# A change to a kernel

A Trainium2 kernel in raw Bass. Each change is traced through the code before it is run; then its result is given, and at the end why.

## The reference

~~~python
import numpy as np
import jax
import jax.numpy as jnp
def _softmax(x, axis=-1):
    return jax.nn.softmax(x, axis=axis)
def _gelu(x):
    return jax.nn.gelu(x, approximate=True)
def _silu(x):
    return jax.nn.silu(x)
def _sigmoid(x):
    return jax.nn.sigmoid(x)
def _layernorm(x, axis=-1, eps=1e-05):
    m = jnp.mean(x, axis=axis, keepdims=True)
    v = jnp.var(x, axis=axis, keepdims=True)
    return (x - m) / jnp.sqrt(v + eps)
def _scatter_add(tgt, idx, src, axis=0):
    return tgt.at[idx].add(src)
def _segment_sum(src, seg, n):
    return jax.ops.segment_sum(src, seg, n)
kernel_name = 'mk_seq_postln_d1_jaxref_r8_12b81b'
def setup_inputs(seed: int=0):
    np.random.seed(seed)
    _w = jnp.asarray
    def _L0_attn_setup():
        import jax, jax.numpy as jnp
        import numpy as np
        _J6 = jnp.array([[0, 0, 0, 0, 0, 1], [0, 0, 0, 0, -1, 0], [0, 0, 0, 1, 0, 0], [0, 0, 1, 0, 0, 0], [0, -1, 0, 0, 0, 0], [1, 0, 0, 0, 0, 0]], dtype=jnp.float32)
        _PAIRS = [(0, 1), (0, 2), (0, 3), (1, 2), (1, 3), (2, 3)]
        _H = 16
        _SCALE = 6.0 ** (-0.5)
        def _plucker_lines(p1, p2):
            parts = [p1[..., i] * p2[..., j] - p1[..., j] * p2[..., i] for i, j in _PAIRS]
            lines = jnp.stack(parts, axis=-1)
            n = jnp.linalg.norm(lines, axis=-1, keepdims=True)
            return lines / jnp.maximum(n, 1e-12)
        key = jax.random.key(seed)
        ks = jax.random.split(key, 9)
        B, T, D, H = (2, 256, 128, _H)
        std = 0.02
        return {'x': jax.random.normal(ks[0], (B, T, D), jnp.float32), 'W1_q': jax.random.normal(ks[1], (4 * H, 2 * D), jnp.float32) * std, 'W2_q': jax.random.normal(ks[2], (4 * H, 2 * D), jnp.float32) * std, 'W1_k': jax.random.normal(ks[3], (4 * H, D), jnp.float32) * std, 'W2_k': jax.random.normal(ks[4], (4 * H, D), jnp.float32) * std, 'Wv': jax.random.normal(ks[5], (D, D), jnp.float32) * std, 'bv': jnp.zeros((D,), jnp.float32), 'Wo': jax.random.normal(ks[6], (D, D), jnp.float32) * std, 'bo': jnp.zeros((D,), jnp.float32)}
    _L0_attn_in = _L0_attn_setup()
    def _L0_ffn_setup():
        import jax, jax.numpy as jnp
        import numpy as np
        B, S, H, I, E_ROUTED, TOP_K = (8, 256, 128, 256, 8, 2)
        def _expert(x, Wg, Wu, Wd):
            return jax.nn.silu(x @ Wg.T) * (x @ Wu.T) @ Wd.T
        key = jax.random.key(seed)
        ks = jax.random.split(key, 9)
        s = 0.02
        return {'x': jax.random.normal(ks[0], (B, S, H), dtype=jnp.float32), 'Wg_s': jax.random.normal(ks[1], (I, H), dtype=jnp.float32) * s, 'Wu_s': jax.random.normal(ks[2], (I, H), dtype=jnp.float32) * s, 'Wd_s': jax.random.normal(ks[3], (H, I), dtype=jnp.float32) * s, 'Wg': jax.random.normal(ks[4], (E_ROUTED, I, H), dtype=jnp.float32) * s, 'Wu': jax.random.normal(ks[5], (E_ROUTED, I, H), dtype=jnp.float32) * s, 'Wd': jax.random.normal(ks[6], (E_ROUTED, H, I), dtype=jnp.float32) * s, 'Wr': jax.random.normal(ks[7], (E_ROUTED, H), dtype=jnp.float32) * s, 'rb': jnp.zeros((E_ROUTED,), dtype=jnp.float32)}
    _L0_ffn_in = _L0_ffn_setup()
    _d = {'L0_attn_x': _L0_attn_in['x'], 'L0_attn_W1_q': _L0_attn_in['W1_q'], 'L0_attn_W2_q': _L0_attn_in['W2_q'], 'L0_attn_W1_k': _L0_attn_in['W1_k'], 'L0_attn_W2_k': _L0_attn_in['W2_k'], 'L0_attn_Wv': _L0_attn_in['Wv'], 'L0_attn_bv': _L0_attn_in['bv'], 'L0_attn_Wo': _L0_attn_in['Wo'], 'L0_attn_bo': _L0_attn_in['bo'], 'L0_ffn_Wg_s': _L0_ffn_in['Wg_s'], 'L0_ffn_Wu_s': _L0_ffn_in['Wu_s'], 'L0_ffn_Wd_s': _L0_ffn_in['Wd_s'], 'L0_ffn_Wg': _L0_ffn_in['Wg'], 'L0_ffn_Wu': _L0_ffn_in['Wu'], 'L0_ffn_Wd': _L0_ffn_in['Wd'], 'L0_ffn_Wr': _L0_ffn_in['Wr'], 'L0_ffn_rb': _L0_ffn_in['rb']}
    _x0 = _d['L0_attn_x']
    _d['L0_attn_x'] = jax.random.normal(jax.random.fold_in(jax.random.key(seed), 1), (16, 512, 128), dtype=_x0.dtype)
    del _x0
    return _d
def reference(L0_attn_x, L0_attn_W1_q, L0_attn_W2_q, L0_attn_W1_k, L0_attn_W2_k, L0_attn_Wv, L0_attn_bv, L0_attn_Wo, L0_attn_bo, L0_ffn_Wg_s, L0_ffn_Wu_s, L0_ffn_Wd_s, L0_ffn_Wg, L0_ffn_Wu, L0_ffn_Wd, L0_ffn_Wr, L0_ffn_rb):
    def _L0_attn_ref(x, W1_q, W2_q, W1_k, W2_k, Wv, bv, Wo, bo):
        import jax, jax.numpy as jnp
        import numpy as np
        _J6 = jnp.array([[0, 0, 0, 0, 0, 1], [0, 0, 0, 0, -1, 0], [0, 0, 0, 1, 0, 0], [0, 0, 1, 0, 0, 0], [0, -1, 0, 0, 0, 0], [1, 0, 0, 0, 0, 0]], dtype=jnp.float32)
        _PAIRS = [(0, 1), (0, 2), (0, 3), (1, 2), (1, 3), (2, 3)]
        _H = 16
        _SCALE = 6.0 ** (-0.5)
        def _plucker_lines(p1, p2):
            parts = [p1[..., i] * p2[..., j] - p1[..., j] * p2[..., i] for i, j in _PAIRS]
            lines = jnp.stack(parts, axis=-1)
            n = jnp.linalg.norm(lines, axis=-1, keepdims=True)
            return lines / jnp.maximum(n, 1e-12)
        B, T, D = x.shape
        H = _H
        dh = D // H
        x_prev = jnp.pad(x[:, :-1, :], ((0, 0), (1, 0), (0, 0)))
        bg = jnp.concatenate([x, x_prev], axis=-1)
        q1 = (bg @ W1_q.T).reshape(B, T, H, 4)
        q2 = (bg @ W2_q.T).reshape(B, T, H, 4)
        k1 = (x @ W1_k.T).reshape(B, T, H, 4)
        k2 = (x @ W2_k.T).reshape(B, T, H, 4)
        q = _plucker_lines(q1, q2).transpose(0, 2, 1, 3)
        k = _plucker_lines(k1, k2).transpose(0, 2, 1, 3)
        Jk = k @ _J6.T
        logits = jnp.einsum('bhtc,bhsc->bhts', q, Jk) * _SCALE
        causal = jnp.tril(jnp.ones((T, T), dtype=bool))
        logits = jnp.where(causal[None, None], logits, -jnp.inf)
        attn = jax.nn.softmax(logits, axis=-1)
        v = (x @ Wv.T + bv).reshape(B, T, H, dh).transpose(0, 2, 1, 3)
        o = jnp.einsum('bhts,bhsd->bhtd', attn, v)
        o = o.transpose(0, 2, 1, 3).reshape(B, T, D)
        return o @ Wo.T + bo
    def _L0_ffn_ref(x, Wg_s, Wu_s, Wd_s, Wg, Wu, Wd, Wr, rb):
        import jax, jax.numpy as jnp
        import numpy as np
        B, S, H, I, E_ROUTED, TOP_K = (8, 256, 128, 256, 8, 2)
        def _expert(x, Wg, Wu, Wd):
            return jax.nn.silu(x @ Wg.T) * (x @ Wu.T) @ Wd.T
        shared = _expert(x, Wg_s, Wu_s, Wd_s)
        logits = jnp.einsum('bsh,eh->bse', x, Wr) + rb
        probs = jax.nn.sigmoid(logits)
        scores, idx = jax.lax.top_k(probs, TOP_K)
        cw = (jax.nn.one_hot(idx, E_ROUTED, dtype=x.dtype) * scores[..., None]).sum(-2)
        out = shared
        for e in range(E_ROUTED):
            out = out + cw[..., e:e + 1] * _expert(x, Wg[e], Wu[e], Wd[e])
        return out
    x = L0_attn_x
    x = _layernorm(x + _L0_attn_ref(x, L0_attn_W1_q, L0_attn_W2_q, L0_attn_W1_k, L0_attn_W2_k, L0_attn_Wv, L0_attn_bv, L0_attn_Wo, L0_attn_bo), axis=-1)
    x = _layernorm(x + _L0_ffn_ref(x, L0_ffn_Wg_s, L0_ffn_Wu_s, L0_ffn_Wd_s, L0_ffn_Wg, L0_ffn_Wu, L0_ffn_Wd, L0_ffn_Wr, L0_ffn_rb), axis=-1)
    return x
_drawn_inputs = setup_inputs
def setup_inputs(seed=0):
    import zlib
    import numpy as np
    out = dict(_drawn_inputs(seed))
    spreads = {'L0_attn_bv': (0.0, 0.352), 'L0_attn_bo': (0.0, 0.1), 'L0_ffn_rb': (0.0, 0.8)}
    factors = {'L0_attn_W1_q': 8.0,
     'L0_attn_W2_q': 8.0,
     'L0_attn_W1_k': 8.0,
     'L0_attn_W2_k': 8.0,
     'L0_attn_Wv': 8.0,
     'L0_ffn_Wg_s': 6.799,
     'L0_ffn_Wu_s': 6.698,
     'L0_ffn_Wd_s': 6.644,
     'L0_ffn_Wg': 8.0,
     'L0_ffn_Wu': 8.0,
     'L0_ffn_Wd': 8.0,
     'L0_ffn_Wr': 8.0}
    for name, (base, spread) in spreads.items():
        noise = np.random.default_rng([zlib.crc32(name.encode()), seed]).standard_normal(out[name].shape)
        drawn = base * np.exp(spread * noise) if base else spread * noise
        out[name] = jnp.asarray(drawn.astype(out[name].dtype))
    for name, factor in factors.items():
        out[name] = (out[name] * factor).astype(out[name].dtype)
    return out
~~~

## The kernel

This version passes the check below. Parts that the changes do not touch are left out, as marked.

~~~python
import concourse.bass as bass
from concourse import mybir
from contextlib import ExitStack
FP32 = mybir.dt.float32
FP16 = mybir.dt.float16
I32 = mybir.dt.int32
ALU = mybir.AluOpType
ACT = mybir.ActivationFunctionType
AX = mybir.AxisListType
P = 128
T = 512
NT = T // P
H = 16
DH = P // H
HP = H // 4
LINE = 6
FEAT = 32
HH = 2 * H
SPLIT_UP = 1024.0
SCALE = 6.0 ** -0.5
NE = 8
FF = 256
EPS = 1e-5
UP = 64.0
H_UP = 8.0
ROW = P + 2
UNIT = 2 * P
CHUNK = 1024
NCHUNK = 5
PIECES = {
# ... lines 31 to 36 left out
BANK_MATE = {(1, 2): (0, 2), (3, 2): (2, 2)}
SQUARES = {
# ... lines 39 to 48 left out
def block_program(nc, x, W1_q, W2_q, W1_k, W2_k, Wv, bv, Wo, bo, Wg_s, Wu_s, Wd_s, Wg, Wu, Wd, Wr, rb, out):
    NB = x.shape[0]
    ctx = ExitStack()
    with ctx:
        def sb(name, shape, dt=FP32):
            return ctx.enter_context(nc.sbuf_tensor(name, shape, dt))
        def pb(name, shape, dt=FP32):
            return ctx.enter_context(nc.psum_tensor(name, shape, dt))
        def sem(name):
            return ctx.enter_context(nc.semaphore(name))
        phase1 = ExitStack()
        def sb1(name, shape, dt=FP32):
            return phase1.enter_context(nc.sbuf_tensor(name, shape, dt))
# ... lines 62 to 116 left out
        NTOK = NB * T
        CAP = NTOK + UNIT
        TAIL = NE * CAP
        x1_dram = nc.dram_tensor("x1_scratch", (NB, T, P), FP32).ap()
        x1T_dram = nc.dram_tensor("x1T_scratch", (NB, P, 2, T), FP16).ap()
        rows_dram = nc.dram_tensor("rows_scratch", (TAIL + UNIT, ROW), FP32).ap()
        z_dram = nc.dram_tensor("z_scratch", (2 * NTOK, P), FP32).ap()
        S = [pb(f"S{i}", [P, CHUNK]) for i in range(2)]
        O = [pb(f"O{i}", [P, T]) for i in range(2)]
        W0 = pb("W0", [P, T])
        W1 = pb("W1", [P, T])
        W = [W0, W1]
# ... lines 129 to 155 left out
        CONSTS = 11 + NE
        PEEL = 4
        def over_batches(eng, body):
            body(0, 0, True, False)
            for b in range(1, PEEL):
                body(b, b % 2, False, False)
            with eng.Fori(PEEL // 2, NB // 2 - 1) as i:
                body(2 * i, 0, False, False)
                body(2 * i + 1, 1, False, False)
            body(NB - 2, 0, False, False)
            body(NB - 1, 1, False, True)
        def routes(b):
            return not (isinstance(b, int) and b < 2)
        def products(dst, many, one):
            d = dst[:, :, :].rearrange("p (s h) l -> p s h l", s=2)
            q_many, k_many = (p12[:, many, s].rearrange("p t h c -> p (t h) c") for s in range(2))
            q_one, k_one = (p12[:, one, s].rearrange("p t h c -> p (t h) c") for s in range(2))
            for i, l0, n in ((0, 0, 3), (1, 3, 2), (2, 5, 1)):
                yield d[:, 0, :, l0:l0 + n], q_many[:, :, i + 1:4], spread(q_one[:, :, i:i + 1], 2, n)
            for j, l0, n in ((1, 0, 1), (2, 1, 2), (3, 3, 3)):
                yield d[:, 1, :, l0:l0 + n], spread(k_many[:, :, j:j + 1], 2, n), k_one[:, :, 0:n]
# ... lines 177 to 185 left out
            def body(b, par, first, last):
                if routes(b):
                    store_x1(b - 2, par)
                    store_x1T(b - 2, par)
# ... lines 190 to 206 left out
        def _(pool):
# ... lines 208 to 241 left out
            def dispatch(c, par, tiles):
                if tiles[0] == 0:
                    pool.wait_ge(rows_ready, c + 1)
                    pool.sem_inc(parted, 1)
                for t in tiles:
                    for k in range(2):
                        pool.indirect_dma_start(
                            out=rows_dram, in_=xrow[:, par, t, k, :], in_offset=None,
                            out_offset=bass.IndirectOffsetOnAxis(ap=slot_i[:, par, k, t:t + 1], axis=0),
                            bounds_check=TAIL - 1, oob_is_err=False).then_inc(rows_out[par], 16)
            def line_products(c):
                pool.wait_ge(proj_read, NT * (c + 1))
                pool.wait_ge(prodB_read, c)
                for dst, many, one in products(prodB, 0, 1):
                    pool.tensor_tensor(dst, many, one, ALU.mult).then_inc(prodB_done, 1)
            def inv_std(c):
                pool.wait_ge(var_done, c + 1)
                pool.tensor_tensor(rstd[:, :], vareps[:, :], minus_half[:, :], ALU.pow).then_inc(rstd_done, 1)
            def mask(b, g, chunks=range(NCHUNK)):
                for c in chunks:
                    pool.wait_ge(s_exp, NCHUNK * HP * b + NCHUNK * g + c + 1)
                    pool.sem_inc(parted, 1)
                    for col, n, step in SQUARES[c]:
                        v = probs[:, g % 2, c, col:col + (n - 1) * step + P] if step == P or n == 1 else None
                        if v is None:
                            v = probs[:, g % 2, c, col:col + n * step].rearrange("p (n k) -> p n k", n=n)[:, :, 0:P]
                        else:
                            v = v.rearrange("p (n k) -> p n k", n=n)
                        pool.affine_select(out=v, in_=v, compare_op=ALU.is_ge, fill=0.0, base=0,
                                           pattern=[[0, n], [1, P]], channel_multiplier=-1).then_inc(masked, 1)
            line_products(0)
            def body(b, par, first, last):
                sends = not (isinstance(b, int) and b < 3)
                mask(b, 0)
                if sends:
                    dispatch(b - 3, 1 - par, (0,))
                mask(b, 1, (0, 1))
                if not last:
                    line_products(b + 1)
                mask(b, 1, (2, 3, 4))
                if sends:
                    dispatch(b - 3, 1 - par, (1,))
                mask(b, 2, (0, 1))
                if sends:
                    dispatch(b - 3, 1 - par, (2,))
                mask(b, 2, (2, 3, 4))
                mask(b, 3, (0, 1))
                if sends:
                    dispatch(b - 3, 1 - par, (3,))
                mask(b, 3, (2, 3, 4))
                if not first:
                    inv_std(b - 1)
            over_batches(pool, body)
            dispatch(NB - 3, 1, range(NT))
            inv_std(NB - 1)
            dispatch(NB - 2, 0, range(NT))
            dispatch(NB - 1, 1, range(NT))
            for par in range(2):
                pool.wait_ge(rows_out[par], 2 * NT * 16 * NB // 2 + 16)
        NMASK = sum(len(v) for v in SQUARES.values())
        NPROD = 6
        @block.tensor
        def _(pe):
# ... lines 305 to 310 left out
            def transpose_x(c, par):
                pe.wait_ge(xin_in[par], 16 * (c // 2 + 1) if isinstance(c, int) else 16 * ((c - par) // 2 + 1))
                for t in range(NT):
                    mm = pe.transpose(W0[:, t * P:(t + 1) * P], x_in[:, par, t, :], ident[:, :])
                mm.then_inc(xT_full, 1)
            def project(c, t):
                w = W[(t + 1) % 2]
                if t == 0:
                    pe.wait_ge(xT_read, c + 1)
                if t >= 2:
                    pe.wait_ge(proj_read, NT * c + t - 1)
                pe.matmul(w[:, 0:3 * P], xT[:, 1 + t * P:1 + (t + 1) * P], w_allT[:, :], start=True, stop=False,
                          skip_group_check=True)
                pe.matmul(w[:, 0:2 * P].rearrange("p (a n) -> p a n", a=2)[:, :, 0:H * 4], xT[:, t * P:(t + 1) * P],
                          w_prevT[:, :].rearrange("p (a n) -> p a n", a=2), start=False, stop=True,
                          skip_group_check=True)\
                    .then_inc(proj_full, 1)
            def transpose_feat(c, g):
                w = W[(g + 1) % 2][:, :].bitcast(FP16).rearrange("p (s n) -> p s n", s=2)
                if g == 0:
                    pe.wait_ge(feat_done, c + 1)
                else:
                    pe.wait_ge(featT_read, HP * c + g - 1)
                for s in range(2):
                    for t in range(NT):
                        first = s * NT * H + t * H + 4 * g
                        mm = pe.transpose(w[:, s, t * P:(t + 1) * P],
                                          feat[:, first:first + 4, :].rearrange("p h f -> p (h f)"), ident16[:, :])
                mm.then_inc(featT_full, 1)
            MATES = len(BANK_MATE)
# ... lines 341 to 361 left out
            def weigh(b, par, g, blocks):
# ... lines 363 to 373 left out
                if blocks[-1] == NT - 1:
                    mm.then_inc(pv_done, 1)
            def transpose_out(c, t, after):
                if t == 0:
                    if isinstance(c, int) and c == NB - 1:
                        pe.wait_ge(rank_read, c)
                    pe.wait_ge(o_read, HP * (c + 1))
                    if after:
                        pe.wait_ge(proj_read, NT * (c + 3))
                    else:
                        pe.wait_ge(y_read, c)
                elif t > 1:
                    pe.wait_ge(outT_read, NT * c + t - 1)
                for g in range(HP):
                    mm = pe.transpose(W[(t + 1) % 2][:, g * P:(g + 1) * P], oT_raw[:, g, t * P:(t + 1) * P], ident[:, :])
                mm.then_inc(outT_full, 1)
            def transpose_o(c):
                pe.wait_ge(outT_read, NT * (c + 1))
                for t in range(NT):
                    mm = pe.transpose(W0[:, t * P:(t + 1) * P], o_tok[:, t, :], ident[:, :])
                mm.then_inc(oT_full, 1)
            def project_out(c):
                pe.wait_ge(oT_read, c + 1)
                for t in range(NT):
                    mm = pe.matmul(W0[:, t * P:(t + 1) * P], oT[:, t * P:(t + 1) * P], w_oT[:, :], start=True, stop=True)
                mm.then_inc(y_full, 1)
# ... lines 400 to 405 left out
            for t in range(NT):
                project(0, t)
            pe.wait_ge(proj_read, NT)
            for g in range(HP):
                transpose_feat(0, g)
            def transpose_x1(c, par):
                pe.wait_ge(split_done, c + 1)
                pe.wait_ge(rank_read, c + 1)
                if not (isinstance(c, int) and c == NB - 1):
                    pe.wait_ge(outT_read, NT * (c + 1) + 3)
                halves = xrow[:, par, :, 0, 0:P].bitcast(FP16)
                w = W1[:, :].bitcast(FP16).rearrange("p (s n) -> p s n", s=2)
                for s in range(2):
                    for t in range(NT):
                        mm = pe.transpose(w[:, s, t * P:(t + 1) * P], halves[:, t, s * P:(s + 1) * P], ident16[:, :])
                mm.then_inc(x1T_full, 1)
            def router(c, par):
                pe.wait_ge(x1T_read, c + 1)
                for t in range(NT):
                    for n, (a, w) in enumerate(((0, 0), (0, 1), (1, 0))):
                        mm = pe.matmul(W1[:, t * NE:(t + 1) * NE], x1T[:, par, a, t * P:(t + 1) * P], wr_T[:, w, :],
                                       start=(n == 0), stop=(n == 2))
                mm.then_inc(logit_full, 1)
            def ranks(c):
                pe.wait_ge(picks_done, c + 1)
                pe.matmul(W1[:, 0:NT * NE], tri[:, :], picks[:, :, :].rearrange("p t e -> p (t e)"), start=True,
                          stop=False, skip_group_check=True)
                for t in range(NT):
                    n = NT - t
                    src = spread(picks[:, t:t + 1, :], 1, n)
                    mm = pe.matmul(W1[:, (t + 1) * NE:(NT + 1) * NE].rearrange("p (n e) -> p n e", n=n), ones16[:, :],
                                   src, start=False, stop=(t == NT - 1), skip_group_check=True)
                mm.then_inc(rank_full, 1)
            def body(b, par, first, last):
                def logits(g, c):
                    scores(b, par, g, (c,))
                logits(0, 0)
                if not first:
                    weigh(b - 1, 1 - par, 3, (0,))
                logits(0, 1)
                if not first:
                    weigh(b - 1, 1 - par, 3, (1, 2, 3))
                if not last:
                    pe.wait_ge(featT_read, HP * (b + 1))
                    transpose_x(b + 1, 1 - par)
                logits(0, 2)
                if routes(b):
                    pe.wait_ge(rank_read, b - 1)
                if not last:
                    project(b + 1, 0)
                logits(0, 3)
                if not last:
                    project(b + 1, 1)
                logits(0, 4)
                if not last:
                    project(b + 1, 2)
                logits(1, 0)
                weigh(b, par, 0, (0,))
                logits(1, 1)
                weigh(b, par, 0, (1, 2, 3))
                if not last:
                    project(b + 1, 3)
                logits(1, 2)
                if not first:
                    transpose_out(b - 1, 0, not last)
                    transpose_out(b - 1, 1, not last)
                logits(1, 3)
                if not first:
                    transpose_out(b - 1, 2, not last)
                    transpose_out(b - 1, 3, not last)
                logits(1, 4)
                if routes(b):
                    transpose_x1(b - 2, par)
                logits(2, 0)
                weigh(b, par, 1, (0,))
                logits(2, 1)
                weigh(b, par, 1, (1, 2, 3))
                logits(2, 2)
                if not first:
                    transpose_o(b - 1)
                logits(2, 3)
                if routes(b):
                    router(b - 2, par)
                if not first:
                    project_out(b - 1)
                logits(2, 4)
                logits(3, 0)
                weigh(b, par, 2, (0,))
                logits(3, 1)
                weigh(b, par, 2, (1, 2, 3))
                if routes(b):
                    pe.wait_ge(logit_read, b - 1)
                if not last:
                    if not first:
                        pe.wait_ge(y_read, b)
                    else:
                        pe.wait_ge(proj_read, 2 * NT)
                for g in range(3):
                    if not last:
                        transpose_feat(b + 1, g)
                    logits(3, 2 + g)
                if not last:
                    transpose_feat(b + 1, 3)
                if routes(b):
                    if not last:
                        pe.wait_ge(featT_read, HP * (b + 1) + 3)
                    ranks(b - 2)
            over_batches(pe, body)
            weigh(NB - 1, 1, 3, (0, 1, 2, 3))
            for t in range(NT):
                transpose_out(NB - 1, t, False)
            transpose_o(NB - 1)
            project_out(NB - 1)
            for c in (NB - 2, NB - 1):
                transpose_x1(c, c % 2)
                router(c, c % 2)
                ranks(c)
        @block.scalar
        def _(act):
            def copy_projection(c, par, t):
                act.wait_ge(proj_full, NT * c + t + 1)
                if t == 0:
                    act.wait_ge(prodB_done, NPROD * c)
                    act.wait_ge(prodB_read, c)
                    if not (isinstance(c, int) and c < 2):
                        act.wait_ge(pv_done, HP * (c - 1))
                act.copy(p12[:, :, :, t].rearrange("p a s h c -> p (a s) (h c)"),
                         W[(t + 1) % 2][:, 0:2 * P].rearrange("p (a n) -> p a n", a=4))
                act.copy(v_aug[:, par, t, :, 0:DH], W[(t + 1) % 2][:, 2 * P:3 * P].rearrange("p (h d) -> p h d", d=DH))\
                    .then_inc(proj_read, 1)
            def exps(b, g, chunks):
                for c in chunks:
                    n = HP * b + g
                    act.wait_ge(s_full, NCHUNK * n + c + 1)
                    if c == 0 and not (isinstance(n, int) and n < 2):
                        act.wait_ge(pv_done, n - 1)
                    act.activation(probs[:, g % 2, c, :], S[(g + c) % 2][:, :], ACT.Exp,
                                   scale=-SCALE / SPLIT_UP ** 2).then_inc(s_exp, 1)
            def copy_out(b, g):
                act.wait_ge(pv_done, HP * b + g + 1)
                if g == 0:
                    act.wait_ge(outT_full, NT * b)
                act.copy(oT_raw[:, g, :], O[g % 2][:, :]).then_inc(o_read, 1)
            def copy_oT(c):
                act.wait_ge(oT_full, c + 1)
                act.copy(oT[:, :], W0[:, :]).then_inc(oT_read, 1)
            def copy_x1T(c, par):
                act.wait_ge(x1T_full, c + 1)
                act.wait_ge(x1T_out[par], 16 * ((c - par) // 2) + 16)
                act.copy(x1T[:, par].rearrange("p s n -> p (s n)"), W1[:, :].bitcast(FP16)).then_inc(x1T_read, 1)
            def tanh_logits(c):
                act.wait_ge(logit_read, c + 1)
                act.activation(rt["prob"][:, :, :], rt["logit"][:, :, :], ACT.Tanh, scale=0.5).then_inc(tanh_done, 1)
            def load_x(c, par):
                act.wait_ge(xres_done, c - 1) if not (isinstance(c, int) and c < 2) else None
                act.dma_start(x_in[:, par], x[bass.ds(c, 1)].rearrange("a (t p) d -> p (a t) d", p=P))\
                    .then_inc(xin_in[par], 16)
            load_x(0, 0)
            load_x(1, 1)
            for t in range(NT):
                copy_projection(0, 0, t)
            def body(b, par, first, last):
                if not first and not last:
                    load_x(b + 1, 1 - par)
                exps(b, 0, (0, 1, 2))
                if not first:
                    copy_out(b - 1, 3)
                exps(b, 0, (3,))
                if not last:
                    copy_projection(b + 1, 1 - par, 0)
                exps(b, 0, (4,))
                if not last:
                    copy_projection(b + 1, 1 - par, 1)
                exps(b, 1, (0,))
                if not last:
                    copy_projection(b + 1, 1 - par, 2)
                exps(b, 1, (1,))
                if not last:
                    copy_projection(b + 1, 1 - par, 3)
                exps(b, 1, (2, 3))
                copy_out(b, 0)
                exps(b, 1, (4,))
                if routes(b):
                    copy_x1T(b - 2, par)
                exps(b, 2, (0, 1, 2))
                copy_out(b, 1)
                if not first:
                    copy_oT(b - 1)
                exps(b, 2, (3, 4))
                exps(b, 3, (0, 1))
                if routes(b):
                    tanh_logits(b - 2)
                exps(b, 3, (2,))
                copy_out(b, 2)
                exps(b, 3, (3, 4))
            over_batches(act, body)
            copy_out(NB - 1, 3)
            copy_oT(NB - 1)
            for c in (NB - 2, NB - 1):
                copy_x1T(c, c % 2)
                tanh_logits(c)
        @block.vector
        def _(dve):
            base, count = [0], [0]
            def chain(ins):
                ins.then_inc(dve_step, 1)
                count[0] += 1
                dve.wait_ge(dve_step, base[0] + count[0])
# ... lines 614 to 643 left out
            def copy_xT(c):
                dve.wait_ge(xT_full, c + 1)
                dve.wait_ge(proj_full, NT * c)
                dve.tensor_copy(xT[:, 1:T + 1], W0[:, :]).then_inc(xT_read, 1)
            def lines_a(c):
                dve.wait_ge(proj_read, NT * (c + 1))
                for dst, many, one in products(prodA, 1, 0):
                    ins = dve.tensor_tensor(dst, many, one, ALU.mult)
                chain(ins)
                dve.wait_ge(prodB_done, NPROD * (c + 1))
                chain(dve.tensor_tensor(prodA[:, :, :], prodA[:, :, :], prodB[:, :, :], ALU.subtract))
                ins = dve.tensor_tensor(prodB[:, :, :], prodA[:, :, :], prodA[:, :, :], ALU.mult)
                chain(ins)
                chain(dve.tensor_reduce(nrm[:, :], prodB[:, :, :], AX.X, ALU.add))
            def lines_b(c):
                chain(dve.tensor_scalar(nrm[:, :], nrm[:, :], 1e-24, None, ALU.max))
                dve.tensor_scalar(nhalf[:, :], nrm[:, :], -0.5, None, ALU.mult)
                chain(dve.tensor_scalar(rs_b[:, :].bitcast(I32), nrm[:, :].bitcast(I32), 1, None,
                                        ALU.logical_shift_right))
                chain(dve.tensor_scalar(rs_a[:, :].bitcast(I32), rs_b[:, :].bitcast(I32), -1.0, float(0x5f3759df),
                                        ALU.mult, ALU.add))
                for _ in range(3):
                    chain(dve.tensor_tensor(rs_b[:, :], rs_a[:, :], rs_a[:, :], ALU.mult))
                    chain(dve.tensor_tensor(rs_b[:, :], rs_b[:, :], nhalf[:, :], ALU.mult))
                    chain(dve.scalar_tensor_tensor(out=rs_a[:, :], in0=rs_b[:, :], scalar=1.5, in1=rs_a[:, :],
                                                   op0=ALU.add, op1=ALU.mult))
# ... lines 670 to 682 left out
            def copy_feat(c, par, g):
                dve.wait_ge(featT_full, HP * c + g + 1)
                dve.tensor_copy(qkT[:, par, g, :, :].rearrange("p s n -> p (s n)"),
                                W[(g + 1) % 2][:, :].bitcast(FP16)).then_inc(featT_read, 1)
            def normalise(c, t):
                dve.wait_ge(outT_full, NT * c + t + 1)
                w = W[(t + 1) % 2][:, :].rearrange("p (h n) -> p h n", n=32)
                chain(dve.reciprocal(rden[:, t, :].rearrange("p (h o) -> p h o", o=1), w[:, :, DH:DH + 1]))
                dve.tensor_tensor(o_tok[:, t, :].rearrange("p (h d) -> p h d", d=DH), w[:, :, 0:DH],
                                  spread(rden[:, t, :].rearrange("p (h o) -> p h o", o=1), 2, DH), ALU.mult)\
                    .then_inc(outT_read, 1)
# ... lines 694 to 707 left out
            def norm_out(c, par):
                dve.wait_ge(rstd_done, c + 1)
                dve.wait_ge(x1_out[par], 16 * ((c - par) // 2) + 16)
                for t in range(NT):
                    ins = dve.tensor_scalar(x1[:, par, t, :], ysum[:, t, :], meanvar[:, t, 0:1], rstd[:, t:t + 1],
                                            ALU.subtract, ALU.mult)
                ins.then_inc(x1_done, 1)
            def split(c, par):
                dve.wait_ge(x1_done, c + 1)
                dve.wait_ge(rows_out[par], 2 * NT * 16 * ((c - par) // 2) + 16)
                h = xrow[:, par, :, 0, 0:P].bitcast(FP16)
                chain(dve.tensor_scalar(h[:, :, 0:P], x1[:, par, :, :], UP, None, ALU.mult))
                chain(dve.scalar_tensor_tensor(out=h[:, :, P:2 * P], in0=x1[:, par, :, :], scalar=UP,
                                               in1=h[:, :, 0:P], op0=ALU.mult, op1=ALU.subtract))
                dve.tensor_copy(xrow[:, par, :, 1, 0:P], xrow[:, par, :, 0, 0:P]).then_inc(split_done, 1)
# ... lines 723 to 745 left out
            def per_expert(v):
                return spread(v.rearrange("p (t o) -> p t o", o=1), 2, NE)
            def slots(c, par):
                dve.wait_ge(rank_full, c + 1)
                slot = rt["slot"][:, :, :]
                chain(dve.tensor_tensor(slot, W1[:, 0:NT * NE].rearrange("p (t e) -> p t e", t=NT),
                                        spread(next_slot[:, :].rearrange("p (o e) -> p o e", o=1), 1, NT), ALU.add))
                dve.tensor_tensor(next_slot[:, :], next_slot[:, :], W1[:, NT * NE:(NT + 1) * NE], ALU.add)\
                    .then_inc(rank_read, 1)
                for k in range(2):
                    ins = dve.tensor_tensor(oneslot[:, k], one[:, k], slot, ALU.mult)
                chain(ins)
                chain(dve.tensor_reduce(slot_f[:, :, :], oneslot[:, :, :, :], AX.X, ALU.add))
                dve.tensor_copy(slot_i[:, par], slot_f[:, :, :]).then_inc(rows_ready, 1)
            def add_bias(c, par):
                dve.wait_ge(xT_full, c + 1)
                dve.tensor_tensor(xres[:, par, :, :], x_in[:, par, :, :],
                                  spread(bo_bc[:, :].rearrange("p (o n) -> p o n", o=1), 1, NT), ALU.add)\
                    .then_inc(xres_done, 1)
            copy_xT(0)
            lines_a(0)
            lines_b(0)
            lines_c(0)
            for g in range(HP):
                copy_feat(0, 0, g)
            add_bias(0, 0)
            def body(b, par, first, last):
                count[0] = 0
                if not last:
                    copy_xT(b + 1)
                if routes(b):
                    norm_out(b - 2, par)
                    split(b - 2, par)
                if not last:
                    lines_a(b + 1)
                if not first:
                    for t in range(NT):
                        normalise(b - 1, t)
                if not last:
                    lines_b(b + 1)
                    lines_c(b + 1)
                if routes(b):
                    read_logits(b - 2)
                if not first:
                    residual(b - 1, 1 - par)
                if not last:
                    copy_feat(b + 1, 1 - par, 0)
                    copy_feat(b + 1, 1 - par, 1)
                if routes(b):
                    choose(b - 2, par)
                if not last:
                    copy_feat(b + 1, 1 - par, 2)
                    copy_feat(b + 1, 1 - par, 3)
                    add_bias(b + 1, 1 - par)
                if routes(b):
                    slots(b - 2, par)
                base[0] = base[0] + count[0]
            per = 4 + (4 + 12 + 2) + 2 + 2 + 13 + 3
            base[0] = count[0]
# ... lines 805 to 815 left out
            body(NB - 2, 0, False, False)
            body(NB - 1, 1, False, True)
            count[0] = 0
            for t in range(NT):
                normalise(NB - 1, t)
            norm_out(NB - 2, 0)
            split(NB - 2, 0)
            residual(NB - 1, 1)
            read_logits(NB - 2)
            choose(NB - 2, 0)
# ... lines 826 to 833 left out
        NX = NE + 1
        NSH = NTOK // UNIT
        NRT = 2 * NTOK // UNIT + NE
        NRING = 4
        phase2 = ctx.enter_context(ExitStack())
        def sb2(name, shape, dt=FP32):
            return phase2.enter_context(nc.sbuf_tensor(name, shape, dt))
# ... lines 841 to 891 left out
        def over_units(eng, body):
            R = NRING
# ... lines 894 to 960 left out
            def body(u, n, r, i, shared):
                if shared:
                    return
                pool.wait_ge(y_ready, n + 1)
                pool.sem_inc(parted, 1)
                for a in range(2):
                    pool.indirect_dma_start(
                        out=z_dram, in_=y[:, r, a, :], in_offset=None,
                        out_offset=bass.IndirectOffsetOnAxis(ap=rows[:, r, a, P + 1:P + 2].bitcast(I32), axis=0),
                        bounds_check=2 * NTOK - 1, oob_is_err=False).then_inc(z_out[r], 16)
# ... lines 971 to 988 left out
        def _(pe):
# ... lines 990 to 1060 left out
            R = NRING
# ... lines 1062 to 1118 left out
        def _(dve):
            count = [0]
            base = [0]
            def chain(ins):
                ins.then_inc(step2, 1)
                count[0] += 1
                dve.wait_ge(step2, base[0] + count[0])
            dve.wait_ge(consts2, 1)
            N, U, E, G = (sch[n][:, :] for n in ("count", "units", "end", "gap"))
# ... lines 1128 to 1139 left out
            def by_unit(v):
                return spread(v.rearrange("p (o e) -> p o e", o=1), 1, NRT)
# ... lines 1142 to 1156 left out
            def copy_xT(n, r):
                dve.wait_ge(xT2_full, n + 1)
                if not (isinstance(n, int) and n < 2):
                    dve.wait_ge(gu_full, NSH + n - 1)
                dve.tensor_copy(xT_rt[:, r % 2].rearrange("p s m -> p (s m)"), W[r % 2][:, 0:UNIT].bitcast(FP16))\
                    .then_inc(xT2_read, 1)
# ... lines 1163 to 1191 left out
            R = NRING
# ... lines 1193 to 1233 left out
_INS = ["L0_attn_x", "L0_attn_W1_q", "L0_attn_W2_q", "L0_attn_W1_k", "L0_attn_W2_k", "L0_attn_Wv", "L0_attn_bv",
        "L0_attn_Wo", "L0_attn_bo", "L0_ffn_Wg_s", "L0_ffn_Wu_s", "L0_ffn_Wd_s", "L0_ffn_Wg", "L0_ffn_Wu",
        "L0_ffn_Wd", "L0_ffn_Wr", "L0_ffn_rb"]
def kernel(**inputs):
# ... lines 1238 to 1242 left out
    for name in _INS:
        a = np.ascontiguousarray(inputs[name])
        arrays[f"in_{name}"] = a
        args.append(nc.dram_tensor(f"in_{name}", a.shape, mybir.dt.from_np(a.dtype), kind="ExternalInput").ap())
    shape = inputs["L0_attn_x"].shape
    out = nc.dram_tensor("out_0", shape, FP32, kind="ExternalOutput").ap()
# ... lines 1249 to 1251 left out
~~~

## The check

Each version is built for the chip and then run in the instruction-level simulator with its race detector on. The run must end, and the outputs must be finite and agree with the reference within bounds. A version can fail by a data race, a semaphore race, a deadlock, NaN or inf, wrong values, a read of memory that it has not written, or a refusal by the build. The simulator fills memory that was never written with NaN and refuses most reads of bytes that still belong to an earlier tile. The race detector takes semaphore waits and drains, with what follows from them, as order. Queue order serves between TensorE's matmuls and transposes, except in the row-tile case below; on another engine it does not order a compute instruction's write after an earlier compute instruction's read, whatever the distance. It also counts as data races, when nothing orders them, two engines on one PSUM bank and 32-partition quadrant, reads included; two matmuls from different row tiles of one tiling mode into one bank and quadrant; and two Pool instructions in which different Q7 cores both read or both write the same 16 partitions, the cores being counted from each operand's start partition. A wait on an engine's compute instruction covers its earlier compute instructions. Most reads of SBUF or PSUM bytes last written under another tensor's name are refused, padding included.

## Change 1, to the kernel above

~~~diff
--- before.py
+++ after.py
@@ -166,6 +166,10 @@
             body(NB - 1, 1, False, True)
         def routes(b):
             return not (isinstance(b, int) and b < 2)
+        def sends(b):
+            return not (isinstance(b, int) and b < 3)
+        def ahead(b):
+            return not (isinstance(b, int) and b + 2 >= NB)
         def products(dst, many, one):
             d = dst[:, :, :].rearrange("p (s h) l -> p s h l", s=2)
             q_many, k_many = (p12[:, many, s].rearrange("p t h c -> p (t h) c") for s in range(2))
@@ -271,27 +275,23 @@
                                            pattern=[[0, n], [1, P]], channel_multiplier=-1).then_inc(masked, 1)
             line_products(0)
             def body(b, par, first, last):
-                sends = not (isinstance(b, int) and b < 3)
+                if routes(b):
+                    inv_std(b - 2)
                 mask(b, 0)
-                if sends:
-                    dispatch(b - 3, 1 - par, (0,))
-                mask(b, 1, (0, 1))
+                mask(b, 1, (0,))
                 if not last:
                     line_products(b + 1)
-                mask(b, 1, (2, 3, 4))
-                if sends:
-                    dispatch(b - 3, 1 - par, (1,))
-                mask(b, 2, (0, 1))
-                if sends:
-                    dispatch(b - 3, 1 - par, (2,))
-                mask(b, 2, (2, 3, 4))
-                mask(b, 3, (0, 1))
-                if sends:
-                    dispatch(b - 3, 1 - par, (3,))
-                mask(b, 3, (2, 3, 4))
-                if not first:
-                    inv_std(b - 1)
+                mask(b, 1, (1, 2, 3, 4))
+                for g, t in ((2, 0), (3, 2)):
+                    mask(b, g, (0,))
+                    if sends(b):
+                        dispatch(b - 3, 1 - par, (t,))
+                    mask(b, g, (1, 2))
+                    if sends(b):
+                        dispatch(b - 3, 1 - par, (t + 1,))
+                    mask(b, g, (3, 4))
             over_batches(pool, body)
+            inv_std(NB - 2)
             dispatch(NB - 3, 1, range(NT))
             inv_std(NB - 1)
             dispatch(NB - 2, 0, range(NT))
@@ -329,7 +329,7 @@
                 w = W[(g + 1) % 2][:, :].bitcast(FP16).rearrange("p (s n) -> p s n", s=2)
                 if g == 0:
                     pe.wait_ge(feat_done, c + 1)
-                else:
+                elif g >= 2 or isinstance(c, int) and c == 0:
                     pe.wait_ge(featT_read, HP * c + g - 1)
                 for s in range(2):
                     for t in range(NT):
@@ -375,13 +375,13 @@
                     mm.then_inc(pv_done, 1)
             def transpose_out(c, t, after):
                 if t == 0:
-                    if isinstance(c, int) and c == NB - 1:
-                        pe.wait_ge(rank_read, c)
                     pe.wait_ge(o_read, HP * (c + 1))
                     if after:
                         pe.wait_ge(proj_read, NT * (c + 3))
                     else:
+                        pe.wait_ge(featT_read, HP * NB)
                         pe.wait_ge(y_read, c)
+                        pe.wait_ge(logit_read, c - 1)
                 elif t > 1:
                     pe.wait_ge(outT_read, NT * c + t - 1)
                 for g in range(HP):
@@ -408,10 +408,12 @@
             pe.wait_ge(proj_read, NT)
             for g in range(HP):
                 transpose_feat(0, g)
+            pe.wait_ge(featT_read, HP)
+            transpose_x(1, 1)
             def transpose_x1(c, par):
                 pe.wait_ge(split_done, c + 1)
                 pe.wait_ge(rank_read, c + 1)
-                if not (isinstance(c, int) and c == NB - 1):
+                if not sends(c + 2):
                     pe.wait_ge(outT_read, NT * (c + 1) + 3)
                 halves = xrow[:, par, :, 0, 0:P].bitcast(FP16)
                 w = W1[:, :].bitcast(FP16).rearrange("p (s n) -> p s n", s=2)
@@ -428,6 +430,8 @@
                 mm.then_inc(logit_full, 1)
             def ranks(c):
                 pe.wait_ge(picks_done, c + 1)
+                if not (isinstance(c, int) and c > NB - 3):
+                    pe.wait_ge(outT_read, NT * (c + 2) + 3)
                 pe.matmul(W1[:, 0:NT * NE], tri[:, :], picks[:, :, :].rearrange("p t e -> p (t e)"), start=True,
                           stop=False, skip_group_check=True)
                 for t in range(NT):
@@ -440,97 +444,97 @@
                 def logits(g, c):
                     scores(b, par, g, (c,))
                 logits(0, 0)
+                if not last:
+                    project(b + 1, 0)
+                logits(0, 1)
+                if not last:
+                    project(b + 1, 1)
+                logits(0, 2)
                 if not first:
                     weigh(b - 1, 1 - par, 3, (0,))
-                logits(0, 1)
+                logits(0, 3)
                 if not first:
                     weigh(b - 1, 1 - par, 3, (1, 2, 3))
-                if not last:
-                    pe.wait_ge(featT_read, HP * (b + 1))
-                    transpose_x(b + 1, 1 - par)
-                logits(0, 2)
-                if routes(b):
-                    pe.wait_ge(rank_read, b - 1)
-                if not last:
-                    project(b + 1, 0)
-                logits(0, 3)
-                if not last:
-                    project(b + 1, 1)
                 logits(0, 4)
                 if not last:
                     project(b + 1, 2)
+                    project(b + 1, 3)
                 logits(1, 0)
-                weigh(b, par, 0, (0,))
-                logits(1, 1)
-                weigh(b, par, 0, (1, 2, 3))
-                if not last:
-                    project(b + 1, 3)
-                logits(1, 2)
                 if not first:
                     transpose_out(b - 1, 0, not last)
                     transpose_out(b - 1, 1, not last)
-                logits(1, 3)
+                logits(1, 1)
                 if not first:
                     transpose_out(b - 1, 2, not last)
                     transpose_out(b - 1, 3, not last)
+                logits(1, 2)
+                weigh(b, par, 0, (0,))
+                logits(1, 3)
+                weigh(b, par, 0, (1, 2, 3))
                 logits(1, 4)
+                if sends(b):
+                    ranks(b - 3)
+                if not first:
+                    transpose_o(b - 1)
+                logits(2, 0)
                 if routes(b):
                     transpose_x1(b - 2, par)
-                logits(2, 0)
+                logits(2, 1)
+                if not first:
+                    project_out(b - 1)
+                logits(2, 2)
                 weigh(b, par, 1, (0,))
-                logits(2, 1)
+                logits(2, 3)
                 weigh(b, par, 1, (1, 2, 3))
-                logits(2, 2)
-                if not first:
-                    transpose_o(b - 1)
-                logits(2, 3)
+                logits(2, 4)
                 if routes(b):
                     router(b - 2, par)
-                if not first:
-                    project_out(b - 1)
-                logits(2, 4)
                 logits(3, 0)
-                weigh(b, par, 2, (0,))
+                if not last:
+                    if first:
+                        pe.wait_ge(proj_read, 2 * NT)
+                    if routes(b):
+                        pe.wait_ge(logit_read, b - 1)
+                    transpose_feat(b + 1, 0)
                 logits(3, 1)
-                weigh(b, par, 2, (1, 2, 3))
-                if routes(b):
-                    pe.wait_ge(logit_read, b - 1)
                 if not last:
                     if not first:
                         pe.wait_ge(y_read, b)
-                    else:
-                        pe.wait_ge(proj_read, 2 * NT)
-                for g in range(3):
-                    if not last:
-                        transpose_feat(b + 1, g)
-                    logits(3, 2 + g)
-                if not last:
+                    transpose_feat(b + 1, 1)
+                logits(3, 2)
+                weigh(b, par, 2, (0,))
+                logits(3, 3)
+                weigh(b, par, 2, (1, 2, 3))
+                logits(3, 4)
+                if not last:
+                    transpose_feat(b + 1, 2)
                     transpose_feat(b + 1, 3)
-                if routes(b):
-                    if not last:
-                        pe.wait_ge(featT_read, HP * (b + 1) + 3)
-                    ranks(b - 2)
+                    if ahead(b):
+                        pe.wait_ge(featT_read, HP * (b + 2))
+                        transpose_x(b + 2, par)
             over_batches(pe, body)
             weigh(NB - 1, 1, 3, (0, 1, 2, 3))
             for t in range(NT):
                 transpose_out(NB - 1, t, False)
+            ranks(NB - 3)
+            transpose_x1(NB - 2, 0)
             transpose_o(NB - 1)
+            router(NB - 2, 0)
             project_out(NB - 1)
-            for c in (NB - 2, NB - 1):
-                transpose_x1(c, c % 2)
-                router(c, c % 2)
-                ranks(c)
+            ranks(NB - 2)
+            transpose_x1(NB - 1, 1)
+            router(NB - 1, 1)
+            ranks(NB - 1)
         @block.scalar
         def _(act):
-            def copy_projection(c, par, t):
+            def copy_points(c, t):
                 act.wait_ge(proj_full, NT * c + t + 1)
                 if t == 0:
                     act.wait_ge(prodB_done, NPROD * c)
                     act.wait_ge(prodB_read, c)
-                    if not (isinstance(c, int) and c < 2):
-                        act.wait_ge(pv_done, HP * (c - 1))
                 act.copy(p12[:, :, :, t].rearrange("p a s h c -> p (a s) (h c)"),
                          W[(t + 1) % 2][:, 0:2 * P].rearrange("p (a n) -> p a n", a=4))
+            def copy_values(c, par, t):
                 act.copy(v_aug[:, par, t, :, 0:DH], W[(t + 1) % 2][:, 2 * P:3 * P].rearrange("p (h d) -> p h d", d=DH))\
                     .then_inc(proj_read, 1)
             def exps(b, g, chunks):
@@ -563,47 +567,52 @@
             load_x(0, 0)
             load_x(1, 1)
             for t in range(NT):
-                copy_projection(0, 0, t)
+                copy_points(0, t)
+                copy_values(0, 0, t)
             def body(b, par, first, last):
-                if not first and not last:
-                    load_x(b + 1, 1 - par)
-                exps(b, 0, (0, 1, 2))
+                if ahead(b):
+                    load_x(b + 2, par)
+                exps(b, 0, (0,))
+                if not last:
+                    copy_points(b + 1, 0)
+                exps(b, 0, (1,))
+                if not last:
+                    copy_points(b + 1, 1)
+                exps(b, 0, (2, 3))
                 if not first:
                     copy_out(b - 1, 3)
-                exps(b, 0, (3,))
-                if not last:
-                    copy_projection(b + 1, 1 - par, 0)
+                if not last:
+                    copy_values(b + 1, 1 - par, 0)
+                    copy_values(b + 1, 1 - par, 1)
                 exps(b, 0, (4,))
                 if not last:
-                    copy_projection(b + 1, 1 - par, 1)
-                exps(b, 1, (0,))
-                if not last:
-                    copy_projection(b + 1, 1 - par, 2)
-                exps(b, 1, (1,))
-                if not last:
-                    copy_projection(b + 1, 1 - par, 3)
-                exps(b, 1, (2, 3))
+                    for t in (2, 3):
+                        copy_points(b + 1, t)
+                        copy_values(b + 1, 1 - par, t)
+                exps(b, 1, (0, 1, 2, 3))
                 copy_out(b, 0)
                 exps(b, 1, (4,))
+                if not first:
+                    copy_oT(b - 1)
+                exps(b, 2, (0,))
                 if routes(b):
                     copy_x1T(b - 2, par)
-                exps(b, 2, (0, 1, 2))
+                exps(b, 2, (1, 2, 3))
                 copy_out(b, 1)
-                if not first:
-                    copy_oT(b - 1)
-                exps(b, 2, (3, 4))
+                exps(b, 2, (4,))
                 exps(b, 3, (0, 1))
                 if routes(b):
                     tanh_logits(b - 2)
-                exps(b, 3, (2,))
+                exps(b, 3, (2, 3))
                 copy_out(b, 2)
-                exps(b, 3, (3, 4))
+                exps(b, 3, (4,))
             over_batches(act, body)
             copy_out(NB - 1, 3)
+            copy_x1T(NB - 2, 0)
             copy_oT(NB - 1)
-            for c in (NB - 2, NB - 1):
-                copy_x1T(c, c % 2)
-                tanh_logits(c)
+            tanh_logits(NB - 2)
+            copy_x1T(NB - 1, 1)
+            tanh_logits(NB - 1)
         @block.vector
         def _(dve):
             base, count = [0], [0]
@@ -650,6 +659,7 @@
                 for dst, many, one in products(prodA, 1, 0):
                     ins = dve.tensor_tensor(dst, many, one, ALU.mult)
                 chain(ins)
+            def lines_a2(c):
                 dve.wait_ge(prodB_done, NPROD * (c + 1))
                 chain(dve.tensor_tensor(prodA[:, :, :], prodA[:, :, :], prodB[:, :, :], ALU.subtract))
                 ins = dve.tensor_tensor(prodB[:, :, :], prodA[:, :, :], prodA[:, :, :], ALU.mult)
@@ -764,24 +774,30 @@
                     .then_inc(xres_done, 1)
             copy_xT(0)
             lines_a(0)
+            lines_a2(0)
             lines_b(0)
             lines_c(0)
             for g in range(HP):
                 copy_feat(0, 0, g)
+            copy_xT(1)
             add_bias(0, 0)
             def body(b, par, first, last):
                 count[0] = 0
-                if not last:
-                    copy_xT(b + 1)
+                if sends(b):
+                    choose(b - 3, 1 - par)
                 if routes(b):
                     norm_out(b - 2, par)
                     split(b - 2, par)
                 if not last:
+                    add_bias(b + 1, 1 - par)
                     lines_a(b + 1)
                 if not first:
                     for t in range(NT):
                         normalise(b - 1, t)
-                if not last:
+                if sends(b):
+                    slots(b - 3, 1 - par)
+                if not last:
+                    lines_a2(b + 1)
                     lines_b(b + 1)
                     lines_c(b + 1)
                 if routes(b):
@@ -789,16 +805,10 @@
                 if not first:
                     residual(b - 1, 1 - par)
                 if not last:
-                    copy_feat(b + 1, 1 - par, 0)
-                    copy_feat(b + 1, 1 - par, 1)
-                if routes(b):
-                    choose(b - 2, par)
-                if not last:
-                    copy_feat(b + 1, 1 - par, 2)
-                    copy_feat(b + 1, 1 - par, 3)
-                    add_bias(b + 1, 1 - par)
-                if routes(b):
-                    slots(b - 2, par)
+                    for g in range(HP):
+                        copy_feat(b + 1, 1 - par, g)
+                if ahead(b):
+                    copy_xT(b + 2)
                 base[0] = base[0] + count[0]
             per = 4 + (4 + 12 + 2) + 2 + 2 + 13 + 3
             base[0] = count[0]
@@ -816,10 +826,12 @@
             body(NB - 2, 0, False, False)
             body(NB - 1, 1, False, True)
             count[0] = 0
+            choose(NB - 3, 1)
+            norm_out(NB - 2, 0)
+            split(NB - 2, 0)
             for t in range(NT):
                 normalise(NB - 1, t)
-            norm_out(NB - 2, 0)
-            split(NB - 2, 0)
+            slots(NB - 3, 1)
             residual(NB - 1, 1)
             read_logits(NB - 2)
             choose(NB - 2, 0)
~~~

### Trace

1. Hunks in order.
 - Helpers: `sends(b)` is false for integers below 3; `ahead(b)` is false for integers with b+2 >= NB.
 - Pool body: `inv_std` moves from the end of body b-1 to the start of body b. Masks and dispatches are respaced. Touches rstd, var_done, rows_ready, masked.
 - `transpose_feat`: the g=1 wait is dropped except for c=0 (W0, featT_read).
 - `transpose_out`, `transpose_x1`, `ranks`: waits on W0/W1 change (rank_read, logit_read, featT_read, outT_read).
 - PE body and tail: `transpose_x` runs one batch earlier, `ranks` one body later.
 - ACT: `copy_projection` splits in two, the pv_done wait goes, and `load_x` takes b+2.
 - DVE: `lines_a` splits; `choose` and `slots` run one body later; `copy_xT` takes b+2; `add_bias(b + 1, 1 - par)` moves to early in the body. Touches xres, xT, picks, xrow.
 - DVE tail is reordered.

2. Pool `inv_std(b-2)` waits `var_done` >= b-1, from residual(b-2) in DVE body b-1. `norm_out(b-2)` in DVE body b waits rstd_done b-1. For b=2: residual(0) ran in body 1, then inv_std(0), then norm_out(0). Does vareps get overwritten early? residual(b-1) follows norm_out(b-2), which waited on rstd_done, so it does not. After the loop, inv_std(NB-2) has residual(NB-2) from body NB-1. The chain is acyclic.

3. Does `dispatch(b-3)` inside group 2 block the masks for ever? It needs rows_ready b-2 from `slots(b-3)`, now in DVE body b. That needs rank_full from `ranks(b-3)`, which PE issues after logits(1,4). `ranks` needs picks_done from `choose(b-3)` at the start of DVE body b, which depends on tanh(b-3) from ACT body b-1. Weigh group 1 needs only group 1 masks, before the dispatch. DVE reaches `slots` after normalise(b-1), whose transposes sit before logits(1,2). Its `split(b-2)` needs rows_out of b-4, dispatched in Pool body b-1. No cycle is visible.

4. PSUM W0/W1. Body b ends by waiting `featT_read, HP * (b + 2)` before `transpose_x(b + 2, par)` into W0. The next body's project(t=0) uses W1 (free by that wait) and waits xT_read, which also frees W0 for t=1. Projects 2 and 3 wait proj_read NT*c+1 and NT*c+2. At b=NB-2 that closing wait is absent, but transpose_out(NB-2) now waits `featT_read, HP * NB`. These uses are ordered.

5. `transpose_feat(b+1, 1)` lacks a featT_read wait. It writes W0, last written by project_out(b-1), and `pe.wait_ge(y_read, b)` precedes it. For b=0, proj_read 8 covers project(1,3). For g=0 on W1, logit_read b-1 covers the router. At b=1, feat_done 3 is signalled after DVE's normalise(0), which covers transpose_out(0,2).

6. `transpose_x1(c)` keeps the outT wait only for c=0, threshold 7. For c=1 (b=3), ranks(0) comes first and waits outT_read 4*2+3 = 11, the same figure as the old NT*(c+1)+3. The rank_read threshold c+1 asks for slots(c-1) with one initial increment, as the former wait `rank_read, b - 1` implies. slots(b-3) runs earlier in body b, so it is met.

7. ACT dropped `pv_done, HP * (c - 1)`. `copy_values(b+1, 1-par, 0)` writes the v_aug half that weigh(b-1) reads. It follows `copy_out(b - 1, 3)`, which waits pv_done HP*(b-1)+4 = HP*b, the same value as the old HP*(c-1) with c=b+1. Weigh(b-1,3) finishes after logits(0,3), before ACT needs it. p12 is guarded by prodB_done and prodB_read in `copy_points` at t=0.

8. `load_x(b+2, par)` waits xres_done b+1, that is add_bias(b) in DVE body b-1. add_bias(b) itself waited xT_full b+1, so both readers of x_in[par] have finished. The preamble loads 0 and 1, so the load of 2 in body 0 waits for 1 increment, from `add_bias(0, 0)`. This closes.

9. `copy_xT(b+2)` waits `proj_full, NT * c` = NT*(b+2): all four projects of b+1, in PE body b, have read xT. The preamble's copy_xT(1) waits proj_full 4. This closes as well.

10. Now `add_bias(b + 1, 1 - par)`. It writes `xres[:, par, :, :]` with its par argument, so slot 1-par. Who still needs that slot? The same body later calls `residual(b - 1, 1 - par)`, and b-1 and b+1 share a parity. The earlier order was residual(b-1), then add_bias(b+1) at the end of the body. Trips by hand:
 - Preamble: add_bias(0,0) puts batch 0 in slot 0.
 - Body 0: add_bias(1,1) fills slot 1; no residual.
 - Body 1 (par 1): add_bias(2,0) puts batch 2 in slot 0, then residual(0,0) runs.
 - Body 2 (par 0): add_bias(3,1) replaces batch 1, then residual(1,1).
 - Middle trip b=8: batch 9 replaces batch 7 in slot 1 before residual(7,1).
 - Body NB-1: no add_bias, so residual(NB-2,0) finds its own batch; the tail residual(NB-1,1) also does.

11. Is xres really what residual adds? The body of `residual` is left out. `add_bias` forms x + `bo_bc`, and the reference needs x plus the attention output plus bo. The printed `norm_out` takes `ysum` and `meanvar`, neither indexed by parity, so residual's parity argument has xres as its evident use. No other printed consumer of xres exists. Can a wait save the old data? add_bias waits only `xT_full, c + 1`, and a third xres slot could not be selected by a 0/1 index.

12. Would the detector call this a race? Writer and reader are both on DVE, with `chain` waits from lines_a through lines_c between them. The write is therefore ordered before the read: batch 2's x is simply used for batch 0. The previous reader of slot 1-par, residual(b-3), lies two bodies back with chained waits after it. Values are finite unit normals, so no NaN arises.

13. DVE counts: the steady body has the same chains in another order, so `per` still fits, and b=3, the last peeled body, already runs every piece. Lines 805 to 815 are left out, so the base arithmetic there stays unseen. picks: choose(c+1) follows slots(c), which waited rank_full. rt["logit"]: read_logits(b-2) follows choose(b-3), which consumes tanh's output.

14. Tail: ranks(NB-3) waits outT_read NT*(NB-1)+3. DVE does choose(NB-3), split(NB-2), normalise, slots(NB-3), matching PE's ranks, transpose_x1(NB-2), transpose_o. ACT copies x1T(NB-2), then oT. W1 and W0 are separate. No hang is seen.

15. Weighing: the synchronisation closes wherever it can be traced. The moved add_bias replaces the residual input of batches 0 to NB-3 with that of the batch two later, on every schedule. Layernorm of the wrong x gives order-one errors in most of the output. The forecast is finite wrong values.

Verdict before the run: it gives wrong values (chance of passing: 5 in 100).

### Result

The version gave wrong values.

~~~text
output 0 (16, 512, 128): relative error 1.320e+00 (under 2e-2 is asked for); farthest at (10, 193, 59): 3.2055442333221436 for -3.741502285003662
~~~

## Trying a fix

Step 10 found this fault: `add_bias(b + 1, 1 - par)` overwrites the `xres` slot before `residual(b - 1, 1 - par)`. Batches 0 to 13 get the input of two batches later; the message's farthest point, batch 10, is among them, and a relative error of 1.320e+00 fits whole rows normalised from wrong inputs.

~~~diff
--- before.py
+++ after.py
@@ -790,5 +790,4 @@
                     split(b - 2, par)
                 if not last:
-                    add_bias(b + 1, 1 - par)
                     lines_a(b + 1)
                 if not first:
@@ -808,4 +807,5 @@
                     for g in range(HP):
                         copy_feat(b + 1, 1 - par, g)
+                    add_bias(b + 1, 1 - par)
                 if ahead(b):
                     copy_xT(b + 2)
~~~

`add_bias` now follows `residual` and the four `copy_feat` waits, as in the passing kernel, so each slot is read before it is refilled; the `y_read` and `featT_full` waits likely order that read too. `load_x(b + 2, par)` needs `xres_done` from the end of the previous DVE body, which depends on nothing in the current ACT body, so no cycle appears. No chain count changes. A fault hidden by the wrong values, in a left-out line, remains possible. Chance of passing: 89 in 100.

The patched version passed the check.

The run confirms that moving this one call restores the values; the patched version was not run on a chip. The patch cures the fault. It gives up the change's early `add_bias`, so `xres_done`, on which `load_x(b + 2, par)` waits, comes only after `residual` and the four feature copies. The load two batches ahead stays. That `residual` reads `xres` rested on left-out lines.

## Why change 1 failed

The deciding rule comes from the code: a two-slot buffer may be refilled only after its last reader. Before the change, the refill for the next batch came after `residual` in the same body, with the waits of `copy_feat` between them. A chip following the same program order would compute the same wrong sums (not run).

The trace in hindsight. The forecast of finite wrong values was right. Step 10 decided it, by running the slots through the first bodies and a middle trip, and step 12 explained why values go wrong rather than a race being reported. Step 11 inferred the reader of `xres` from a left-out body; the patched version, which moves only this call, bears that out. Step 13 left the base arithmetic in unprinted lines open, and step 3 said only that no cycle was visible. The patched version passes with the other edits in place, which settles both doubts for this check.

To carry over. When a reordering moves the refill of a parity-indexed buffer, check that it still follows the last read of the batch two earlier in that slot, even when both are on one engine and a race detector would see them as ordered.
